# A change to a kernel

A Trainium2 kernel in raw Bass. Each change is traced through the code before it is run; then its result is given, and at the end why.

## The inputs

From the reference program:

~~~python
kernel_name = 'mk_xattn_seq_d1_seqx_r4_64a91f'
~~~

The reference program's inputs, by name, type and shape:

~~~text
x: float32 [16, 112, 320]
ctx_2048: float32 [16, 375, 512]
fside_S_0: float32 [112]
L0_xattn_W_q: float32 [320, 320]
L0_xattn_W_k: float32 [512, 320]
L0_xattn_W_v: float32 [512, 320]
L0_xattn_W_k_ip: float32 [512, 320]
L0_xattn_W_v_ip: float32 [512, 320]
L0_xattn_W_out: float32 [320, 320]
L0_xattn_b_out: float32 [320]
~~~

## The kernel

This version passes the check below. Parts that the changes do not touch are left out, as marked.

~~~python
import concourse.bass as bass
from concourse import mybir
from concourse.alu_op_type import AluOpType as ALU
from contextlib import ExitStack
F32 = mybir.dt.float32
F16 = mybir.dt.float16
ACT = mybir.ActivationFunctionType
AX = mybir.AxisListType
B, S, C = 16, 112, 320
T, E = 375, 512
NIP = 4
TX = T - NIP
H = 20
DH = C // H
P = 128
EC = E // P
CC = (C + P - 1) // P
# ... lines 18 to 20 left out
TROWS = [min(TC, TX - i * TC) for i in range(NT)]
VW = DH + 1 + NIP
NB = 18
# ... lines 24 to 29 left out
META = 1 + NIP
EPS = 1e-12
SEM_SCALE = 0.5
W_UP = 64.0
G_DOWN = 1.0 / 64.0
Q_SCALE = DH ** -0.5
# ... lines 36 to 43 stand in the diff
NL = 4
WHOLE = (PIECE_Q, PIECES_K[-1], PIECE_TURN_G)
MAKE_STEP, TAKE_STEP = {}, {}
# ... lines 47 to 50 left out
NX = EC + 1
PIECES_TEXT, PIECE_X = tuple(range(EC)), EC
SPLIT_STEP = {2: 0, 4: 1, 7: 2, 9: 3, 11: 4}
POOL_LATER = 2
POOL_PIECES = (2, 3, PIECE_X)
DVE_PIECES = tuple(k for k in range(NX) if k not in POOL_PIECES)
# ... lines 57 to 75 left out
T_PAD = NT * P
K_PITCH = T_PAD
OWN_ROW, EXTRA_ROW, ROW_STEP = (0, 1, 4, 5), (2, 3, 6, 7), 8
def part(a, k):
# ... lines 80 to 87 left out
def place(a, k):
    return START_ORDER.index(k) if a.n == 0 else k
def channels(j):
    return P if j < CC - 1 else CR
class Batch:
    def __init__(self, n, odd, pair):
        self.n, self.odd, self.pair = n, odd, pair
    def next(self):
        return Batch(self.n + 1, 1 - self.odd, self.pair + self.odd)
    def last(self):
        return Batch(self.n - 1, 1 - self.odd, self.pair - (1 - self.odd))
def build(nc, x, x_t, ctx_t, ip, ip_t, mask, w_q, w_k, w_v, w_k_ip, w_v_ip, w_out, b_out, out):
# ... lines 100 to 105 left out
    with stack:
        def sb(name, shape, dt=F32):
            return stack.enter_context(nc.sbuf_tensor(name, shape, dt))
        def ps(name, shape):
            return stack.enter_context(nc.psum_tensor(name, shape, F32))
        def sem(name):
            return stack.enter_context(nc.semaphore(name))
        ident = sb("ident", [P, P])
# ... lines 114 to 117 left out
        wq_sb = sb("wq_sb", [P, CC, CC * P])
        wo_sb = sb("wo_sb", [P, CC, C])
        wq_hi = sb("wq_hi", [P, CC, CC * P], F16)
        wq_lo = sb("wq_lo", [P, CC, CC * P], F16)
        wo_hi = sb("wo_hi", [P, CC, C], F16)
        wo_lo = sb("wo_lo", [P, CC, C], F16)
        w_raw = sb("w_raw", [P, EC, 4, C])
        w_hi = sb("w_hi", [P, EC, 2, C], F16)
        w_lo = sb("w_lo", [P, EC, 2, C], F16)
        wk_last = sb("wk_last", [P, EC, 2, CR], F16)
        ip_rows = sb("ip_rows", [B * NIP, E])
        ip_sq = sb("ip_sq", [B * NIP, E])
        ip_norm = sb("ip_norm", [B * NIP, 4])
        minus_half = sb("minus_half", [P, H])
        ip_diag = sb("ip_diag", [B * NIP, B * NIP])
        ip_inv = sb("ip_inv", [S, NIP, B])
# ... lines 134 to 139 stand in the diff
        x_sb = [sb(f"x_sb{i}", [S, C]) for i in range(2)]
        xt_sb = [sb(f"xt_sb{i}", [P, CC, S]) for i in range(2)]
        x_bias = [sb(f"x_bias{i}", [S, C]) for i in range(2)]
        text_hi = [sb(f"text_hi{i}", [P, EC, T_PAD], F16) for i in range(2)]
        text_lo = [sb(f"text_lo{i}", [P, EC, T_PAD], F16) for i in range(2)]
        x_hi = sb("x_hi", [P, CC, S], F16)
        x_lo = sb("x_lo", [P, CC, S], F16)
        k_hi = sb("k_hi", [P, CC, K_PITCH], F16)
# ... lines 148 to 152 left out
        q_st = [sb(f"q_st{i}", [P, NB, P], F16) for i in range(2)]
# ... lines 154 to 171 left out
        fexp = sb("fexp", [S, H, NIP])
        fprob = sb("fprob", [S, H, NIP])
        fprob_T = sb("fprob_T", [H * NIP, S])
        text_out = sb("text_out", [S, C])
# ... lines 176 to 178 left out
        out_sb = sb("out_sb", [S, C])
        ps_score = [ps(f"ps_score{i}", [P, 512]) for i in range(2)]
        ps_pT = ps("ps_pT", [P, 512])
        ps_gram = [ps(f"ps_gram{i}", [P, 512]) for i in range(2)]
# ... lines 183 to 188 stand in the diff
        s_xt = [sem(f"s_xt{i}") for i in range(2)]
        s_ctx0 = [sem(f"s_ctx0_{e}") for e in range(EC)]
        s_vip_out, s_vip_in = sem("s_vip_out"), sem("s_vip_in")
        s_kst = [sem(f"s_kst{i}") for i in range(2)]
        s_qst = [sem(f"s_qst{i}") for i in range(2)]
        s_first = sem("s_first")
        s_k_out, s_q_out = ([sem(f"s_{n}_out{i}") for i in range(2)] for n in "kq")
        s_move_out, s_moved, s_store = sem("s_move_out"), sem("s_moved"), sem("s_store")
        s_zero, s_const, s_stack, s_wsplit_hi, s_wsplit_lo = (sem(n) for n in ("s_zero", "s_const", "s_stack", "s_wsplit_hi", "s_wsplit_lo"))
        s_wk_last = sem("s_wk_last")
        s_pool_set, s_fill, s_ipsq, s_ipdiag = sem("s_pool_set"), sem("s_fill"), sem("s_ipsq"), sem("s_ipdiag")
        s_setup_pe, s_setup_ev = sem("s_setup_pe"), sem("s_setup_ev")
        s_prep, s_prep_hi, s_prep_lo, s_part_lo = sem("s_prep"), sem("s_prep_hi"), sem("s_prep_lo"), sem("s_part_lo")
        s_split_hi, s_split_lo, s_split_pool = sem("s_split_hi"), sem("s_split_lo"), sem("s_split_pool")
        s_xbias, s_kip = sem("s_xbias"), sem("s_kip")
        s_score, s_low, s_prob = sem("s_score"), sem("s_low"), sem("s_prob")
        s_ip_score = sem("s_ip_score")
        s_pT, s_pT_hi, s_pT_lo = sem("s_pT"), sem("s_pT_hi"), sem("s_pT_lo")
        s_prob_16, s_dual = sem("s_prob_16"), sem("s_dual")
        s_gram, s_val, s_quad, s_half = sem("s_gram"), sem("s_val"), sem("s_quad"), sem("s_half")
        s_early = sem("s_early")
        s_vals, s_chain, s_soft, s_rn = sem("s_vals"), sem("s_chain"), sem("s_soft"), sem("s_rn")
        s_fin_exp, s_attn_hi = sem("s_fin_exp"), sem("s_attn_hi")
        s_text_out, s_fin, s_fin_ev = sem("s_text_out"), sem("s_fin"), sem("s_fin_ev")
        SETUP_BANKS = (ps_prep[0], ps_gram[0], ps_gram[1])
        block = stack.enter_context(nc.Block())
        def reached(eng, s, value):
            if not (isinstance(value, int) and value <= 0):
                eng.wait_ge(s, value)
# ... lines 218 to 221 left out
        def load_rows(eng, dst, src, s):
            eng.dma_start(dst[:, 0:CC - 1, 0:C], src[0:(CC - 1) * P, :].rearrange("(c p) n -> p c n", p=P)).then_inc(s, 16)
            eng.dma_start(dst[0:CR, CC - 1, 0:C], src[(CC - 1) * P:C, :]).then_inc(s, 16)
        def load_context_weight(eng, i):
            eng.dma_start(w_raw[:, :, i, :], (w_k, w_v, w_k_ip, w_v_ip)[i].rearrange("(c p) n -> p c n", p=P)).then_inc(s_w[i], 16)
        def q_to_dram(eng, a, hl):
            eng.dma_start(q_bounce[a.odd, hl].rearrange("(c p) s -> p c s", p=P), (q_hi, q_lo)[hl][:, :, :]).then_inc(s_q_out[hl], 16)
        def k_to_dram(eng, a, hl, c0=0, c1=CC):
            eng.dma_start(k_bounce[a.odd, hl, c0 * P:c1 * P].rearrange("(c p) t -> p c t", p=P), (k_hi, k_lo)[hl][:, c0:c1, :]).then_inc(s_k_out[hl], 16)
        def stack_q(eng, a, term, s):
            src, p0 = q_bounce[a.odd, term // 2], OWN_ROW[term]
            eng.dma_start(q_st[a.odd][p0:P:ROW_STEP, :, 0:S], src[0:NB * DH].rearrange("(t p) s -> p t s", p=DH)).then_inc(s, 16)
        def stack_q_extra(eng, a, term, e, s):
            p0, c0 = EXTRA_ROW[term], (NB + e) * DH - (CC - 1) * P
            eng.dma_start(q_st[a.odd][p0:P:ROW_STEP, e * XP:(e + 1) * XP, S:P],
                          (q_hi, q_lo)[term // 2][c0:c0 + DH, CC - 1, :].rearrange("p (j c) -> p j c", c=XR)).then_inc(s, 16)
        def stack_k(eng, a, term, s, t0=0, t1=NB):
            src, p0 = k_bounce[a.odd, term % 2], OWN_ROW[term]
            eng.dma_start(k_st[a.odd][p0:P:ROW_STEP, t0:t1, :], src[t0 * DH:t1 * DH].rearrange("(t p) s -> p t s", p=DH)).then_inc(s, 16)
        def stack_k_extra(eng, a, term, e, s):
            p0, c0 = EXTRA_ROW[term], (NB + e) * DH - (CC - 1) * P
            eng.dma_start(k_st[a.odd][p0:P:ROW_STEP, e * XP:(e + 1) * XP, :],
                          (k_hi, k_lo)[term % 2][c0:c0 + DH, CC - 1, :].unsqueeze(1).to_broadcast([DH, XP, K_PITCH])).then_inc(s, 16)
# ... lines 245 to 252 left out
        def _(sp):
            def load_ctx(a):
                sp.wait_ge(s_split_hi, NX * (a.n - 1) + PIECES_TEXT[-1] + 1)
                sp.wait_ge(s_split_lo, len(DVE_PIECES) * a.n)
                sp.wait_ge(s_split_pool, len(POOL_PIECES) * a.n - 1)
                sp.dma_start(ctx_sb[:, :, :], ctx_t[a.n, :, :].rearrange("(c p) t -> p c t", p=P)).then_inc(s_ctx, 16)
            def load_xt(a):
                reached(sp, s_split_hi, NX * (a.n - 1))
                reached(sp, s_split_pool, len(POOL_PIECES) * (a.n - 1))
                sp.dma_start(xt_sb[a.odd][:, 0:CC - 1, :], x_t[a.n, 0:(CC - 1) * P, :].rearrange("(c p) s -> p c s", p=P)).then_inc(s_xt[a.odd], 16)
                sp.dma_start(xt_sb[a.odd][0:CR, CC - 1, :], x_t[a.n, (CC - 1) * P:C, :]).then_inc(s_xt[a.odd], 16)
# ... lines 264 to 266 left out
            def bounce_q(a):
                if a.n >= 2:
                    sp.wait_ge(s_qst[a.odd], stacked_q(a.last().last()))
                sp.wait_ge(s_prep_hi, NM * a.n + place(a, PIECE_Q) + 1)
                q_to_dram(sp, a, 0)
                sp.wait_ge(s_prep_lo, NM * a.n + place(a, PIECE_Q) + 1)
                q_to_dram(sp, a, 1)
            def bring_q_extra(a, e, s):
                reached(sp, s_score, NB * (a.n - 1))
                sp.wait_ge(s_stack, 1)
                sp.wait_ge(s_prep_lo, NM * a.n + place(a, PIECE_Q) + 1)
                for term in range(4):
                    stack_q_extra(sp, a, term, e, s)
            def bring_q(a):
                for hl in range(2):
                    sp.wait_ge(s_q_out[hl], 16 * (a.n + 1))
                    for term in (2 * hl, 2 * hl + 1):
                        stack_q(sp, a, term, s_qst[a.odd])
            def bring_k_extra(a, e, s):
# ... lines 286 to 288 left out
                sp.wait_ge(s_prep_hi, NM * a.n + place(a, PIECES_K[-1]) + 1)
                sp.wait_ge(s_prep_lo, NM * a.n + place(a, PIECES_K[-1]) + 1)
                for term in (0, 2, 1, 3):
                    stack_k_extra(sp, a, term, e, s)
            def bounce_k(a, last, c0=0, c1=CC):
                if a.n >= 2:
                    sp.wait_ge(s_kst[a.odd], stacked_k(a.last().last()))
                sp.wait_ge(s_prep_hi, NM * a.n + place(a, last) + 1)
                k_to_dram(sp, a, 0, c0, c1)
                sp.wait_ge(s_prep_lo, NM * a.n + place(a, last) + 1)
                k_to_dram(sp, a, 1, c0, c1)
            def bring_k(a, s, t0=0, t1=NB, stores=2):
                for hl in range(2):
                    sp.wait_ge(s_k_out[hl], 16 * (a.n + stores))
                    for term in (hl, 2 + hl):
                        stack_k(sp, a, term, s, t0, t1)
# ... lines 305 to 310 left out
                sp.dma_start(meta_bounce.rearrange("e j p w -> p (e j) w"), meta[b.odd][S:P, 0:NBX, :]).then_inc(s_move_out, 16)
            def move_rows(b):
                sp.wait_ge(s_move_out, 32 * (b.n + 1))
# ... lines 314 to 320 stand in the diff
                sp.wait_ge(s_pool_set, 2)
                vip_view = scratch.rearrange("(n b) c -> n b c", n=NIP)
                for h in range(h0, h1):
                    sp.dma_start(vip_diag[h * NIP:(h + 1) * NIP, :, h * DH:(h + 1) * DH],
# ... lines 325 to 337 stand in the diff
            load_xt(Batch(1, 1, 0))
            load_ctx(Batch(1, 1, 0))
            sp.wait_ge(s_kip, 1)
# ... lines 341 to 349 stand in the diff
            load_rows(sp, wo_sb, w_out, s_wo)
            load_x(start)
# ... lines 352 to 382 left out
        def _(pool):
            for x_ in xt_sb:
                nc.gpsimd.memset(x_[:, CC - 1, :], 0.0)
            nc.gpsimd.memset(wq_sb[:, 0:CC - 1, C:CC * P], 0.0)
            for w_ in (wq_sb, wo_sb):
                last = nc.gpsimd.memset(w_[:, CC - 1, :], 0.0)
            last.then_inc(s_zero, 1)
            nc.gpsimd.memset(ident[:, :], 0.0).then_inc(s_fill, 1)
            pool.wait_ge(s_fill, 1)
            nc.gpsimd.affine_select(out=ident[:, :], in_=ident[:, :], compare_op=ALU.not_equal, fill=1.0,
                                    base=0, pattern=[[-1, P]], channel_multiplier=1).then_inc(s_const, 1)
            for t_ in (*text_hi, *text_lo):
                nc.gpsimd.memset(t_[:, :, T:T_PAD], 0.0)
            for k_ in (k_hi, k_lo):
                nc.gpsimd.memset(k_[:, CC - 1, :], 0.0)
                nc.gpsimd.memset(k_[:, 0:CC - 1, T:K_PITCH], 0.0)
            for t_ in (pT_hi, pT_lo):
                nc.gpsimd.memset(t_[:, :, :, S:S_PAD], 0.0)
            for t_ in (kip_hi, kip_lo):
                nc.gpsimd.memset(t_[:, CC - 1, :, :], 0.0)
            nc.gpsimd.memset(ident_16[:, :], 0.0).then_inc(s_fill, 1)
# ... lines 404 to 409 stand in the diff
            nc.gpsimd.memset(ones[:, :], 1.0)
            nc.gpsimd.memset(attn[:, C:CC * P], 0.0)
            nc.gpsimd.memset(prob[:, :, TX:T], 0.0)
# ... lines 413 to 427 stand in the diff
            def residual(a):
                pool.wait_ge(s_x[a.odd], 16 * (a.pair + 1))
# ... lines 430 to 433 left out
            def batch_k_ip(a):
                pool.wait_ge(s_kst[1 - a.odd], stacked_k(a.last()))
                if a.n == 1:
                    pool.wait_ge(s_first, 2 * FIRST)
                for k_, ip in ((k_hi, kip_hi), (k_lo, kip_lo)):
                    last = nc.gpsimd.tensor_copy(k_[:, :, TX:T], ip[:, :, :, bass.ds(a.n, 1)].rearrange("p c n a -> p c (n a)"))
                last.then_inc(s_kip, 1)
            pool.wait_ge(s_ipsq, 1)
            pool.wait_ge(s_pool_set, 1)
            nc.gpsimd.tensor_tensor(ip_norm[:, 2:3], ip_norm[:, 1:2], minus_half[0:B * NIP, 0:1], ALU.pow).then_inc(s_pool_set, 1)
# ... lines 444 to 453 stand in the diff
                pool.wait_ge(s_prob_16, g + 1)
                reached(pool, s_quad, g - 1)
                nc.gpsimd.tensor_tensor(dual[0:r, t % 2, :], prob[0:r, g % 4, 0:TX], prob_16[0:r, t % 2, :], ALU.subtract).then_inc(s_dual, 1)
# ... lines 457 to 483 left out
            def body(b, prepare, turning, finishing):
                for t in range(NB):
# ... lines 486 to 498 left out
                    if turning and SPLIT_STEP.get(t - POOL_LATER) in POOL_PIECES:
                        split_lo(b.next().next(), SPLIT_STEP[t - POOL_LATER])
            def tail(b):
                for step in range(TEXT_OUT_STEP + 1):
                    end(b.last(), step)
# ... lines 504 to 518 stand in the diff
                part = range(half0 * EC // 2, half1 * EC // 2)
                if half0 == 0:
                    reached(pe, s_prep_lo, NM * a.n + place(a, k) + 1 - len(banks))
                    reached(pe, s_fin_ev, NF * (a.n - 2) + sum(step <= at for step in FINISH_STEP))
                if (k == PIECE_Q or k in PIECES_K and a.n) and half0 == 0:
# ... lines 524 to 530 stand in the diff
                    j = PIECES_K.index(k)
# ... lines 532 to 538 stand in the diff
                        for e in part:
                            nc.tensor.matmul(bank[:, 0:TX], wk_last[:, e, :, :].rearrange("p a c -> p (a c)"), text[0][:, e, 0:TX],
                                             start=(e == 0), stop=(e == EC - 1), skip_group_check=True)
                            last = nc.tensor.matmul(bank[:, 0:TX], wk_last[:, e, :, :].rearrange("p a c -> p (a c)"), text[1][:, e, 0:TX],
                                                    start=False, stop=(e == EC - 1), skip_group_check=True)
                elif k == PIECE_Q:
                    for j in range(CC):
                        last = split3(bank[:, j * S:(j + 1) * S], lambda h_, c: (wq_hi, wq_lo)[h_][:, c, j * P:(j + 1) * P],
                                      lambda h_, c: (x_hi, x_lo)[h_][:, c, :], CC)
                elif k in PIECES_G:
                    i = PIECES_G.index(k)
                    m, n0 = TROWS[i], i * TC
                    hi, lo = text
                    if k == PIECE_TURN_G and half0 == 0:
                        g, blocks = gram_hi[a.odd], bank[:, TURNED_G:G_DIAG].bitcast(F16)
# ... lines 554 to 563 stand in the diff
                            last = nc.tensor.matmul(bank[:, c:T - n0], l[:, e, n0:n0 + P], r_[:, e, n0 + c:T],
                                                    start=(e == 0 and term == 0), stop=(e == EC - 1 and term == 2), skip_group_check=True)
                else:
                    i = PIECES_V.index(k)
                    m, n0 = TROWS[i], i * TC
                    last = split3(bank[:, 0:C], lambda h_, e: text[h_][:, e, n0:n0 + P],
                                  lambda h_, e: w[h_][:, e, 1, :], EC, part)
                if half1 == 2:
                    last.then_inc(s_prep, 1)
            def scores(b, t):
                g = NB * b.n + t
                if t == 0:
                    if b.n == 0:
                        pe.wait_ge(s_first, 2 * FIRST)
                if t == (0 if b.n else XP):
                    pe.wait_ge(s_kst[b.odd], stacked_k(b))
                    pe.wait_ge(s_qst[b.odd], stacked_q(b))
# ... lines 581 to 591 left out
            def products(b, t):
# ... lines 593 to 600 left out
                def gram_part(i):
                    hi = pT_hi[0:TROWS[i], t % 2, i, :]
# ... lines 603 to 625 left out
            def finish(f, k, made):
                bank = ps_prep[(k + 1) % 2]
                pe.wait_ge(s_prep_lo, made)
                reached(pe, s_fin_ev, NF * f.n + k)
                if k == 0:
                    pe.wait_ge(s_soft, SOFT * (f.n + 1))
                    last = nc.tensor.transpose(bank[0:H * NIP, 0:S], fprob[:, :, :].rearrange("s h n -> s (h n)"), ident[0:S, 0:S])
                elif k == 1:
                    pe.wait_ge(s_vip_in, 16 * H)
                    last = nc.tensor.matmul(bank[0:S, 0:C], fprob_T[:, :], vip_diag[:, f.n, :] if isinstance(f.n, int)
                                            else vip_diag[:, bass.ds(f.n, 1), :].rearrange("p a c -> p (a c)"), start=True, stop=True)
                elif k == 2:
# ... lines 638 to 677 stand in the diff
                last = nc.tensor.matmul(ps_prep[1][0:64, 64:64 + C], ip_T[:, e, :], w_raw[:, e, 3, :], start=(e == 0), stop=(e == EC - 1))
            last.then_inc(s_setup_pe, 1)
            transposes(start, 0)
# ... lines 681 to 703 left out
        def _(act):
            def split_hi(a, k, first=False):
# ... lines 706 to 717 left out
                last.then_inc(s_split_hi, 1)
            def make_hi(a, k, banks=ps_prep):
                bank = banks[place(a, k) % len(banks)]
                act.wait_ge(s_prep, NM * a.n + place(a, k) + 1)
                if k in PIECES_K:
                    j = PIECES_K.index(k)
                    if k == PIECES_K[-1]:
                        reached(act, s_kst[1 - a.odd], stacked_k(a.last()))
                        reached(act, s_first, 2 * FIRST if a.n == 1 else 0)
                    m = channels(j)
                    last = nc.scalar.activation(k_hi[0:m, j, 0:TX], bank[0:m, 0:TX], ACT.Copy, scale=1.0 / W_UP)
                elif k == PIECE_Q:
                    reached(act, s_qst[1 - a.odd], stacked_q(a.last()))
                    reached(act, s_first, 2 * FIRST if a.n == 1 else 0)
                    last = nc.scalar.activation(q_hi[:, :, :], bank[:, 0:CC * S].rearrange("p (c s) -> p c s", s=S),
                                                ACT.Copy, scale=-Q_SCALE / W_UP)
                elif k in PIECES_G:
                    i = PIECES_G.index(k)
                    m, n0 = TROWS[i], i * TC
                    if i == 0:
                        reached(act, s_val, NB * (a.n - 1))
                    if k == PIECE_TURN_G:
                        nc.scalar.activation(gram_hi[a.odd][:, 1, 0:TC], bank[0:TC, TURNED_G:G_DIAG].bitcast(F16)[:, 0:TC], ACT.Copy)
                    nc.scalar.activation(gram_hi[a.odd][0:m, i, n0:TX], bank[0:m, 0:TX - n0], ACT.Copy, scale=G_DOWN)
                    if i < NT - 1:
                        nc.scalar.activation(gram_2hi[0:m, i, n0 + m:TX], bank[0:m, m:TX - n0], ACT.Copy, scale=2 * G_DOWN)
                    last = nc.scalar.activation(val[a.odd][0:m, i, :, DH + 1:VW],
                                                bank[0:m, TX - n0:T - n0].unsqueeze(1).to_broadcast([m, H, NIP]), ACT.Copy, scale=G_DOWN)
                else:
                    i = PIECES_V.index(k)
                    m = TROWS[i]
                    last = nc.scalar.activation(val[a.odd][0:m, i, :, 0:DH], bank[0:m, 0:C].rearrange("p (h d) -> p h d", d=DH),
                                                ACT.Copy, scale=1.0 / W_UP)
                last.then_inc(s_prep_hi, 1)
            def exps(b, t):
# ... lines 753 to 755 left out
                nc.scalar.activation(prob[0:r, g % 4, 0:TX], ps_score[t % 2][0:r, 0:TX], ACT.Exp, bias=low[0:r, g % 4:g % 4 + 1],
                                     scale=-1.0).then_inc(s_prob, 1)
                if t == 0:
                    reached(act, s_soft, SOFT * (b.n - 2) + SOFT_ARGS)
                nc.scalar.activation(meta[b.odd][0:r, t, 1:META], ps_score[t % 2][0:r, TX:T], ACT.Copy).then_inc(s_ip_score, 1)
            def probs_hi(b, t):
# ... lines 762 to 764 left out
                nc.scalar.activation(pT_hi[:, t % 2, :, 0:r], ps_pT[0:TC, 0:NT * r].rearrange("p (c s) -> p c s", s=r), ACT.Copy).then_inc(s_pT_hi, 1)
            def halve(b, t):
# ... lines 767 to 769 left out
                nc.scalar.activation(prob_16[0:r, t % 2, :], prob[0:r, g % 4, 0:TX], ACT.Copy, scale=0.5).then_inc(s_prob_16, 1)
            def half_out(b, n):
# ... lines 772 to 776 left out
                nc.scalar.activation(raw[0:r, t0:t1, 0:w], ps_val[0:r, 0:(t1 - t0) * BW].rearrange("p (t w) -> p t w", w=BW)[:, :, 0:w],
                                     ACT.Copy).then_inc(s_half, 1)
# ... lines 779 to 782 left out
            def attn_out(f):
                act.wait_ge(s_fin, NF * f.n + 3)
                nc.scalar.activation(attn_hi[:, :, :].rearrange("p c s -> p (c s)"), ps_prep[1][:, 0:CC * S], ACT.Copy).then_inc(s_attn_hi, 1)
            def store(f):
                act.wait_ge(s_fin_ev, NF * (f.n + 1))
                act.dma_start(out[f.n, :, :], out_sb[:, :]).then_inc(s_store, 16)
            start = Batch(0, 0, 0)
            def split_weight(hi, raw, s, loads):
# ... lines 791 to 819 stand in the diff
            make_hi(start, PIECES_V[1], SETUP_BANKS)
            exps(start, 0)
            exps(start, 1)
            make_hi(start, PIECES_V[2], SETUP_BANKS)
# ... lines 824 to 854 left out
            def tail(b):
# ... lines 856 to 858 left out
                act.wait_ge(s_store, 16 * B)
            all_batches(body, tail)
        @block.vector
        def _(dve):
            def low_part(out_, psum, scale, hi):
                return nc.vector.scalar_tensor_tensor(out=out_, in0=psum, scalar=scale, in1=hi, op0=ALU.mult, op1=ALU.subtract)
            def add_part(io, psum, scale):
                return nc.vector.scalar_tensor_tensor(out=io, in0=psum, scalar=scale, in1=io, op0=ALU.mult, op1=ALU.add)
            def split_lo(a, k):
                dve.wait_ge(s_split_hi, NX * a.n + k + 1)
                if k in PIECES_TEXT:
                    hi, lo = (t[a.odd][:, k, 0:T] for t in (text_hi, text_lo))
                    last = nc.vector.tensor_tensor(lo, ctx_sb[:, k, :], hi, ALU.subtract)
                else:
                    last = nc.vector.tensor_tensor(x_lo[:, :, :], xt_sb[a.odd][:, :, :], x_hi[:, :, :], ALU.subtract)
                last.then_inc(s_split_pool if k in POOL_PIECES else s_split_lo, 1)
            def make_lo(a, k, banks=ps_prep):
                bank = banks[place(a, k) % len(banks)]
                dve.wait_ge(s_prep_hi, NM * a.n + place(a, k) + 1)
                if k in PIECES_K:
                    j = PIECES_K.index(k)
                    m = channels(j)
                    if k == PIECES_K[-1]:
                        reached(dve, s_kst[1 - a.odd], stacked_k(a.last()))
                        reached(dve, s_first, 2 * FIRST if a.n == 1 else 0)
                    last = low_part(k_lo[0:m, j, 0:TX], bank[0:m, 0:TX], 1.0 / W_UP, k_hi[0:m, j, 0:TX])
                    if k == PIECES_K[-1]:
                        last.then_inc(s_part_lo, 1)
                        dve.wait_ge(s_part_lo, part(a, k))
                        last = add_part(k_lo[0:m, j, 0:TX], bank[m:2 * m, 0:TX], 1.0 / W_UP)
                elif k == PIECE_Q:
                    reached(dve, s_qst[1 - a.odd], stacked_q(a.last()))
                    reached(dve, s_first, 2 * FIRST if a.n == 1 else 0)
                    last = low_part(q_lo[:, :, :], bank[:, 0:CC * S].rearrange("p (c s) -> p c s", s=S), -Q_SCALE / W_UP, q_hi[:, :, :])
                elif k in PIECES_G:
                    i = PIECES_G.index(k)
                    m, n0 = TROWS[i], i * TC
                    if i == 0:
                        reached(dve, s_val, NB * (a.n - 1))
                    g, gl, v = gram_hi[a.odd], gram_lo[a.odd], val[a.odd]
                    low_part(gl[0:m, i, n0:n0 + m], bank[0:m, 0:m], G_DOWN, g[0:m, i, n0:n0 + m]).then_inc(s_part_lo, 1)
                    if i < NT - 1:
                        low_part(gl[0:m, i, n0 + m:TX], bank[0:m, m:TX - n0], 2 * G_DOWN, gram_2hi[0:m, i, n0 + m:TX])
                    low_part(v[0:m, i, :, VW + DH + 1:2 * VW],
                             bank[0:m, TX - n0:T - n0].unsqueeze(1).to_broadcast([m, H, NIP]), G_DOWN, v[0:m, i, :, DH + 1:VW])
                    if k == PIECE_TURN_G:
                        nc.vector.tensor_copy(g[0:m, 2, 0:2 * TC].rearrange("p (i t) -> p i t", t=TC),
                                              bank[0:m, TURNED_G:G_DIAG].bitcast(F16)[:, P:3 * P].rearrange("p (i t) -> p i t", t=P)[:, :, 0:TC])
                    dve.wait_ge(s_part_lo, part(a, k))
                    last = add_part(gl[0:m, i, n0:n0 + m], bank[0:m, G_DIAG:G_DIAG + m], 2 * G_DOWN)
                else:
                    i = PIECES_V.index(k)
                    m = TROWS[i]
                    last = low_part(val[a.odd][0:m, i, :, VW:VW + DH], bank[0:m, 0:C].rearrange("p (h d) -> p h d", d=DH),
                                    1.0 / W_UP, val[a.odd][0:m, i, :, 0:DH])
                last.then_inc(s_prep_lo, 1)
            def minimum(b, t):
# ... lines 916 to 918 left out
                nc.vector.tensor_reduce(low[0:r, g % 4:g % 4 + 1], ps_score[t % 2][0:r, 0:TX], AX.X, ALU.min).then_inc(s_low, 1)
            def probs_lo(b, t):
                g, r = NB * b.n + t, rows(t)
                dve.wait_ge(s_pT_hi, g + 1)
                nc.vector.tensor_tensor(pT_lo[:, t % 2, :, 0:r], ps_pT[0:TC, 0:NT * r].rearrange("p (c s) -> p c s", s=r),
                                        pT_hi[:, t % 2, :, 0:r], ALU.subtract).then_inc(s_pT_lo, 1)
# ... lines 925 to 990 left out
            def finish(f, k):
                bank = ps_prep[(k + 1) % 2]
                dve.wait_ge(s_fin, NF * f.n + k + 1)
                if k == 0:
                    last = nc.vector.tensor_copy(fprob_T[:, :], bank[0:H * NIP, 0:S])
                elif k == 1:
                    dve.wait_ge(s_text_out, f.n + 1)
                    last = nc.vector.tensor_tensor(attn[:, 0:C], bank[0:S, 0:C], text_out[:, :], ALU.add)
                elif k == 2:
                    dve.wait_ge(s_attn_hi, f.n + 1)
                    hi, lo = (t[:, :, :].rearrange("p c s -> p (c s)") for t in (attn_hi, attn_lo))
                    last = nc.vector.tensor_tensor(lo, bank[:, 0:CC * S], hi, ALU.subtract)
                else:
                    reached(dve, s_store, 16 * f.n)
                    last = nc.vector.scalar_tensor_tensor(out=out_sb[:, :], in0=bank[0:S, 0:C], scalar=1.0 / W_UP, in1=x_bias[f.odd][:, :],
# ... lines 1006 to 1038 stand in the diff
                                           op0=ALU.mult, op1=ALU.add, accum_out=ip_norm[:, 0:1]).then_inc(s_chain, 1)
            dve.wait_ge(s_chain, 1)
            nc.vector.tensor_scalar(ip_norm[:, 1:2], ip_norm[:, 0:1], EPS * EPS, None, ALU.max).then_inc(s_ipsq, 1)
            make_lo(start, PIECES_G[2], SETUP_BANKS)
# ... lines 1043 to 1045 left out
            nc.vector.tensor_scalar(ip_diag[:, :], ident[0:64, 0:64], ip_norm[:, 3:4], None, ALU.mult).then_inc(s_ipdiag, 1)
            for k in PIECES_V[:2]:
                make_lo(start, k, SETUP_BANKS)
            minimum(start, 0)
            minimum(start, 1)
# ... lines 1051 to 1057 stand in the diff
            minimum(start, 2)
            def body(b, prepare, turning, finishing):
                later = 0 if prepare else SOFT_LATER
                def softly(t, place):
                    if finishing and (t - later, place) in SOFT_AT:
                        soft(b.last(), SOFT_AT[t - later, place])
                for t in range(NB):
# ... lines 1065 to 1072 left out
                        probs_lo(b.next(), 0)
                    if prepare and t in TAKE_STEP:
                        make_lo(b.next(), TAKE_STEP[t])
# ... lines 1076 to 1082 stand in the diff
                    if turning and SPLIT_STEP.get(t) in DVE_PIECES:
                        split_lo(b.next().next(), SPLIT_STEP[t])
                    for k in range(SOFT_NORMS):
# ... lines 1086 to 1113 left out
~~~

## The check

Each version is built for the chip and then run in the instruction-level simulator with its race detector on. The run must end, and the outputs must be finite and agree with the reference within bounds. A version can fail by a data race, a semaphore race, a deadlock, NaN or inf, wrong values, a read of memory that it has not written, or a refusal by the build. The simulator fills memory that was never written with NaN and refuses most reads of bytes that still belong to an earlier tile.

## Change 1, to the kernel above

~~~diff
--- before.py
+++ after.py
@@ -36,8 +36,8 @@
 NM = 10
 PIECE_Q, PIECES_K, PIECES_V, PIECES_G = 0, (2, 3, 1), (5, 7, 8), (4, 6, 9)
 PIECE_TURN_G = PIECES_G[-1]
-START_ORDER = (*PIECES_G[:2], PIECES_K[2], PIECES_K[0], PIECE_Q, PIECES_K[1], PIECES_G[2], *PIECES_V)
-WARM_UP, STAY_WARM = 9, 8
+START_ORDER = (PIECES_K[0], PIECES_K[2], PIECE_Q, PIECES_K[1], *PIECES_G, *PIECES_V)
+WARM_UP, STAY_WARM = 6, 2
 WO_STEP, FIRST_K_IP_STEP = 10, 3
 TURNED_G = 160
 G_DIAG = 384
@@ -134,6 +134,7 @@
         ip_T = sb("ip_T", [P, EC, B * NIP])
         kip_hi = sb("kip_hi", [P, CC, NIP, B], F16)
         kip_lo = sb("kip_lo", [P, CC, NIP, B], F16)
+        kip_rows = sb("kip_rows", [B * NIP, C])
         vip_rows = sb("vip_rows", [B * NIP, C])
         vip_diag = sb("vip_diag", [H * NIP, B, C])
         ctx_sb = sb("ctx_sb", [P, EC, T])
@@ -183,6 +184,8 @@
         ps_val = ps("ps_val", [P, 512])
         ps_prep = [ps(f"ps_prep{i}", [P, 512]) for i in range(2)]
         s_w = [sem(f"s_w{i}") for i in range(4)]
+        s_wk0 = [sem(f"s_wk0_{e}") for e in range(EC)]
+        s_wk_hi, s_wk_lo = sem("s_wk_hi"), sem("s_wk_lo")
         s_wq, s_wo, s_ip, s_ip_t = sem("s_wq"), sem("s_wo"), sem("s_ip"), sem("s_ip_t")
         s_small = sem("s_small")
         s_ctx, s_x = sem("s_ctx"), [sem(f"s_x{i}") for i in range(2)]
@@ -314,7 +317,7 @@
                 sp.dma_start(raw[0:S, NB:H, 0:2 * VW], raw_bounce.rearrange("e j p w -> (j p) e w")).then_inc(s_moved, 16)
                 sp.dma_start(meta[b.odd][0:S, NB:H, :], meta_bounce.rearrange("e j p w -> (j p) e w")).then_inc(s_moved, 16)
             def bring_v_ip():
-                sp.wait_ge(s_setup_ev, 4)
+                sp.wait_ge(s_setup_ev, 5)
                 sp.dma_start(scratch[:, :], vip_rows[:, :]).then_inc(s_vip_out, 16)
             def spread_v_ip(h0, h1):
                 sp.wait_ge(s_vip_out, 16)
@@ -325,13 +328,13 @@
                                  vip_view[:, :, h * DH:(h + 1) * DH]).then_inc(s_vip_in, 16)
             start = Batch(0, 0, 0)
             for e in range(EC):
+                sp.dma_start(w_raw[:, e, 0, :], w_k[e * P:(e + 1) * P, :]).then_inc(s_wk0[e], 16)
                 sp.dma_start(ctx_sb[:, e, :], ctx_t[0, e * P:(e + 1) * P, :]).then_inc(s_ctx0[e], 16)
-            load_context_weight(sp, 0)
-            sp.dma_start(ip_T[:, :, :], ip_t.rearrange("(c p) n -> p c n", p=P)).then_inc(s_ip_t, 16)
-            load_context_weight(sp, 2)
             sp.wait_ge(s_zero, 1)
             load_xt(start)
             load_rows(sp, wq_sb, w_q, s_wq)
+            sp.dma_start(ip_T[:, :, :], ip_t.rearrange("(c p) n -> p c n", p=P)).then_inc(s_ip_t, 16)
+            load_context_weight(sp, 2)
             load_context_weight(sp, 1)
             load_context_weight(sp, 3)
             sp.dma_start(ip_rows[:, :], ip[:, :]).then_inc(s_ip, 16)
@@ -341,9 +344,10 @@
             bounce_k(start, PIECES_K[0], 0, 1)
             bring_k_extra(start, 0, s_first)
             bring_k(start, s_first, 0, XP, stores=1)
+            bring_q_extra(start, 0, s_first)
+            bounce_k(start, PIECES_K[1], 1, CC)
+            bring_q_extra(start, 1, s_qst[0])
             bring_k_extra(start, 1, s_kst[0])
-            bring_q_extra(start, 1, s_qst[0])
-            bounce_k(start, PIECES_K[1], 1, CC)
             bring_k(start, s_kst[0], XP, NB)
             sp.dma_start(bias_sb[:, :], b_out.partition_broadcast(S)).then_inc(s_small, 16)
             sp.dma_start(mask_sb[:, :], mask.rearrange("(s a) -> s a", a=1)).then_inc(s_small, 16)
@@ -404,6 +408,16 @@
             pool.wait_ge(s_fill, 2)
             nc.gpsimd.affine_select(out=ident_16[:, :], in_=ident_16[:, :], compare_op=ALU.not_equal, fill=1.0,
                                     base=0, pattern=[[-1, P]], channel_multiplier=1).then_inc(s_const, 1)
+            def split_lo(a, k):
+                pool.wait_ge(s_split_hi, NX * a.n + k + 1)
+                if k in PIECES_TEXT:
+                    hi, lo = (t[a.odd][:, k, 0:T] for t in (text_hi, text_lo))
+                    last = nc.gpsimd.tensor_tensor(lo, ctx_sb[:, k, :], hi, ALU.subtract)
+                else:
+                    last = nc.gpsimd.tensor_tensor(x_lo[:, :, :], xt_sb[a.odd][:, :, :], x_hi[:, :, :], ALU.subtract)
+                last.then_inc(s_split_pool, 1)
+            for k in POOL_PIECES[:-1]:
+                split_lo(Batch(0, 0, 0), k)
             nc.gpsimd.memset(q_st[0][:, :, :], 0.0)
             nc.gpsimd.memset(k_st[0][:, NBX:NB, :], 0.0).then_inc(s_stack, 1)
             nc.gpsimd.memset(minus_half[:, :], -0.5)
@@ -413,15 +427,6 @@
             for v in val:
                 nc.gpsimd.memset(v[:, :, :, DH:DH + 1], 1.0)
                 nc.gpsimd.memset(v[:, :, :, VW + DH:VW + DH + 1], 0.0)
-            def split_lo(a, k):
-                pool.wait_ge(s_split_hi, NX * a.n + k + 1)
-                if k in PIECES_TEXT:
-                    hi, lo = (t[a.odd][:, k, 0:T] for t in (text_hi, text_lo))
-                    last = nc.gpsimd.tensor_tensor(lo, ctx_sb[:, k, :], hi, ALU.subtract)
-                else:
-                    last = nc.gpsimd.tensor_tensor(x_lo[:, :, :], xt_sb[a.odd][:, :, :], x_hi[:, :, :], ALU.subtract)
-                last.then_inc(s_split_pool, 1)
-            pool.wait_ge(s_prep, 1)
             split_lo(Batch(0, 0, 0), PIECE_X)
             nc.gpsimd.memset(q_st[1][:, :, :], 0.0)
             nc.gpsimd.memset(vip_diag[:, :, :], 0.0).then_inc(s_pool_set, 1)
@@ -444,10 +449,12 @@
             for k in POOL_PIECES:
                 split_lo(Batch(1, 1, 0), k)
             def clear_rows():
-                pool.wait_ge(s_wsplit_hi, 3)
-                pool.wait_ge(s_wsplit_lo, 3)
+                pool.wait_ge(s_wk_hi, EC)
+                pool.wait_ge(s_wk_lo, EC)
+                pool.wait_ge(s_wsplit_hi, 2)
+                pool.wait_ge(s_wsplit_lo, 2)
                 pool.wait_ge(s_wk_last, 2)
-                pool.wait_ge(s_setup_pe, 2)
+                pool.wait_ge(s_setup_pe, 3)
                 nc.gpsimd.memset(k_st[1][:, NBX:NB, :], 0.0).then_inc(s_stack, 1)
             def duals(b, t):
                 g, r = NB * b.n + t, rows(t)
@@ -504,15 +511,26 @@
             all_batches(body, tail)
         @block.tensor
         def _(pe):
-            def split3(dst, parts_l, parts_r, chunks, part=None):
+            def stay_warm(n):
+                for _ in range(n):
+                    nc.tensor.transpose(ps_val[:, 0:P], ident[:, :], ident[:, :])
+            def split3(dst, parts_l, parts_r, chunks, part=None, first=False):
                 n, total = 0, 3 * chunks
                 for c in range(chunks):
+                    if first:
+                        own = [d for d in range(c + 1) if d in DVE_PIECES]
+                        pe.wait_ge(s_wk_lo, c + 1)
+                        pe.wait_ge(s_split_lo, len(own))
+                        reached(pe, s_split_pool, c + 1 - len(own))
                     for a, b_ in ((0, 0), (0, 1), (1, 0)):
                         if part is None or c in part:
                             last = nc.tensor.matmul(dst, parts_l(a, c), parts_r(b_, c), start=(n == 0), stop=(n == total - 1))
                         n += 1
+                    if first and c < chunks - 1:
+                        stay_warm(STAY_WARM)
                 return last
             w = (w_hi, w_lo)
+            start = Batch(0, 0, 0)
             def make(a, k, banks=ps_prep, half0=0, half1=2, at=0):
                 bank = banks[place(a, k) % len(banks)]
                 text = (text_hi[a.odd], text_lo[a.odd])
@@ -524,7 +542,7 @@
                     pe.wait_ge(s_split_pool, len(POOL_PIECES) * (a.n + 1))
                     pe.wait_ge(s_split_lo, len(DVE_PIECES) * (a.n + 1))
                 if a.n == 1 and place(a, k) == 1 and half0 == 0:
-                    pe.wait_ge(s_setup_ev, 4)
+                    pe.wait_ge(s_setup_ev, 5)
                 if k == PIECE_TURN_G and half0 == 0:
                     pe.wait_ge(s_prep_hi, NM * a.n + place(a, PIECES_G[1]) + 1)
                 if k in PIECES_K:
@@ -532,7 +550,7 @@
                     m = channels(j)
                     if j < CC - 1:
                         last = split3(bank[:, 0:TX], lambda h_, e: w[h_][:, e, 0, j * P:(j + 1) * P],
-                                      lambda h_, e: text[h_][:, e, 0:TX], EC, part)
+                                      lambda h_, e: text[h_][:, e, 0:TX], EC, part, place(start, k) == 0 and a.n == 0)
                     else:
                         if isinstance(a.n, int) and a.n == 0:
                             pe.wait_ge(s_wk_last, 2)
@@ -554,10 +572,6 @@
                         for n, (r0, c0) in enumerate(((0, 1), (0, 2), (1, 2))):
                             nc.tensor.transpose(blocks[0:TROWS[c0], n * P:n * P + TC], g[:, r0, c0 * TC:c0 * TC + TROWS[c0]], ident_16[0:TC, 0:TC])
                     for e in part:
-                        if a.n == 0 and i == 0:
-                            own = [d for d in range(e + 1) if d in DVE_PIECES]
-                            pe.wait_ge(s_split_lo, len(own))
-                            reached(pe, s_split_pool, e + 1 - len(own))
                         nc.tensor.matmul(bank[:, G_DIAG:G_DIAG + m], hi[:, e, n0:n0 + P], lo[:, e, n0:n0 + m],
                                          start=(e == 0), stop=(e == EC - 1), skip_group_check=True)
                         for term, l, r_, c in ((0, hi, hi, 0), (1, hi, lo, m), (2, lo, hi, m)):
@@ -638,40 +652,38 @@
                     for c in range(CC):
                         last = nc.tensor.transpose(bank[:, c * S:(c + 1) * S], attn[:, c * P:(c + 1) * P], ident[0:S, 0:S])
                 else:
-                    pe.wait_ge(s_wsplit_lo, 4)
+                    pe.wait_ge(s_wsplit_lo, 3)
                     last = split3(bank[0:S, 0:C], lambda h_, c: (attn_hi, attn_lo)[h_][:, c, :],
                                   lambda h_, c: (wo_hi, wo_lo)[h_][:, c, :], CC)
                 last.then_inc(s_fin, 1)
-            start = Batch(0, 0, 0)
             pe.wait_ge(s_const, 1)
-            for _ in range(WARM_UP):
-                nc.tensor.transpose(ps_val[:, 0:P], ident[:, :], ident[:, :])
-            pe.wait_ge(s_const, 2)
-            for k in PIECES_G[:2]:
+            stay_warm(WARM_UP)
+            for k in (PIECES_K[0], PIECES_K[2]):
                 make(start, k, SETUP_BANKS)
-            for _ in range(STAY_WARM):
-                nc.tensor.transpose(ps_val[:, 0:P], ident[:, :], ident[:, :])
             pe.wait_ge(s_ip_t, 16)
             pe.wait_ge(s_w[2], 16)
-            for j in range(CC):
-                for e in range(EC):
-                    last = nc.tensor.matmul(ps_prep[1][0:channels(j), j * 64:(j + 1) * 64], w_raw[:, e, 2, j * P:j * P + channels(j)],
-                                            ip_T[:, e, :], start=(e == 0), stop=(e == EC - 1))
+            for e in range(EC):
+                last = nc.tensor.matmul(ps_prep[1][0:B * NIP, 0:C], ip_T[:, e, :], w_raw[:, e, 2, :], start=(e == 0), stop=(e == EC - 1))
             last.then_inc(s_setup_pe, 1)
             pe.wait_ge(s_wsplit_lo, 1)
-            for k in (PIECES_K[2], PIECES_K[0]):
+            make(start, PIECE_Q, SETUP_BANKS)
+            pe.wait_ge(s_setup_ev, 1)
+            for j in range(CC):
+                last = nc.tensor.transpose(ps_prep[1][0:channels(j), C + j * 64:C + (j + 1) * 64], kip_rows[:, j * P:j * P + channels(j)],
+                                           ident[0:B * NIP, 0:B * NIP])
+            last.then_inc(s_setup_pe, 1)
+            make(start, PIECES_K[1], SETUP_BANKS)
+            pe.wait_ge(s_const, 2)
+            for k in PIECES_G:
                 make(start, k, SETUP_BANKS)
             pe.wait_ge(s_wsplit_lo, 2)
-            for k in (PIECE_Q, PIECES_K[1], PIECES_G[2]):
-                make(start, k, SETUP_BANKS)
-            pe.wait_ge(s_wsplit_lo, 3)
             for k in PIECES_V[:2]:
                 make(start, k, SETUP_BANKS)
             scores(start, 0)
             scores(start, 1)
             make(start, PIECES_V[2], SETUP_BANKS)
             pe.wait_ge(s_ipdiag, 1)
-            pe.wait_ge(s_setup_ev, 2)
+            pe.wait_ge(s_setup_ev, 3)
             nc.tensor.matmul(ps_prep[1][0:S, 0:64], ones[:, :], ip_diag[:, :], start=True, stop=True)
             pe.wait_ge(s_w[3], 16)
             for e in range(EC):
@@ -791,29 +803,28 @@
                 act.wait_ge(s, 16 * loads)
                 nc.scalar.activation(hi, raw, ACT.Copy, scale=W_UP).then_inc(s_wsplit_hi, 1)
             for k in PIECES_TEXT:
+                act.wait_ge(s_wk0[k], 16)
+                nc.scalar.activation(w_hi[:, k, 0, :], w_raw[:, k, 0, :], ACT.Copy, scale=W_UP).then_inc(s_wk_hi, 1)
                 split_hi(start, k, first=True)
-            split_weight(w_hi[:, :, 0, :], w_raw[:, :, 0, :], s_w[0], 1)
             nc.scalar.activation(wk_last[:, :, 0, :], w_raw[:, :, 0, C - CR:C], ACT.Copy, scale=W_UP).then_inc(s_wk_last, 1)
-            for k in PIECES_G[:2]:
-                make_hi(start, k, SETUP_BANKS)
+            make_hi(start, PIECES_K[0], SETUP_BANKS)
+            split_weight(wq_hi[:, :, :], wq_sb[:, :, :], s_wq, 2)
             split_hi(start, PIECE_X)
-            split_weight(wq_hi[:, :, :], wq_sb[:, :, :], s_wq, 2)
+            make_hi(start, PIECES_K[2], SETUP_BANKS)
             split_weight(w_hi[:, :, 1, :], w_raw[:, :, 1, :], s_w[1], 1)
-            for k in (PIECES_K[2], PIECES_K[0], PIECE_Q):
-                make_hi(start, k, SETUP_BANKS)
+            make_hi(start, PIECE_Q, SETUP_BANKS)
             act.wait_ge(s_prep_hi, place(start, PIECE_Q) + 1)
             q_to_dram(act, start, 0)
             act.wait_ge(s_prep_lo, place(start, PIECE_Q) + 1)
             q_to_dram(act, start, 1)
+            make_hi(start, PIECES_K[1], SETUP_BANKS)
+            make_hi(start, PIECES_G[0], SETUP_BANKS)
             act.wait_ge(s_stack, 1)
-            for term in range(4):
-                stack_q_extra(act, start, term, 0, s_first)
-            make_hi(start, PIECES_K[1], SETUP_BANKS)
             for hl in range(2):
                 act.wait_ge(s_q_out[hl], 16)
                 for term in (2 * hl, 2 * hl + 1):
                     stack_q(act, start, term, s_first)
-            make_hi(start, PIECES_G[2], SETUP_BANKS)
+                make_hi(start, PIECES_G[1 + hl], SETUP_BANKS)
             make_hi(start, PIECES_V[0], SETUP_BANKS)
             for k in range(NX):
                 split_hi(Batch(1, 1, 0), k)
@@ -1006,33 +1017,37 @@
                                                           op0=ALU.mult, op1=ALU.add)
                 last.then_inc(s_fin_ev, 1)
             start = Batch(0, 0, 0)
-            for k in PIECES_TEXT:
-                split_lo(start, k)
             def split_weight(n, lo, raw, hi):
                 dve.wait_ge(s_wsplit_hi, n + 1)
                 low_part(lo, raw, W_UP, hi).then_inc(s_wsplit_lo, 1)
-            split_weight(0, w_lo[:, :, 0, :], w_raw[:, :, 0, :], w_hi[:, :, 0, :])
+            for k in PIECES_TEXT:
+                dve.wait_ge(s_wk_hi, k + 1)
+                low_part(w_lo[:, k, 0, :], w_raw[:, k, 0, :], W_UP, w_hi[:, k, 0, :]).then_inc(s_wk_lo, 1)
+                if k in DVE_PIECES:
+                    split_lo(start, k)
             low_part(wk_last[:, :, 1, :], w_raw[:, :, 0, C - CR:C], W_UP, w_hi[:, :, 0, C - CR:C]).then_inc(s_wk_last, 1)
-            for k in PIECES_G[:2]:
-                make_lo(start, k, SETUP_BANKS)
+            make_lo(start, PIECES_K[0], SETUP_BANKS)
+            split_weight(0, wq_lo[:, :, :], wq_sb[:, :, :], wq_hi[:, :, :])
+            make_lo(start, PIECES_K[2], SETUP_BANKS)
             dve.wait_ge(s_setup_pe, 1)
+            nc.vector.tensor_copy(kip_rows[:, :], ps_prep[1][0:B * NIP, 0:C]).then_inc(s_setup_ev, 1)
+            dve.wait_ge(s_setup_pe, 2)
             for m, c0, c1 in ((P, 0, CC - 1), (CR, CC - 1, CC)):
-                last = nc.vector.tensor_copy(kip_hi[0:m, c0:c1, :, :].rearrange("p c n b -> p (c n b)"), ps_prep[1][0:m, c0 * 64:c1 * 64])
+                last = nc.vector.tensor_copy(kip_hi[0:m, c0:c1, :, :].rearrange("p c n b -> p (c n b)"), ps_prep[1][0:m, C + c0 * 64:C + c1 * 64])
             last.then_inc(s_setup_ev, 1)
-            dve.wait_ge(s_setup_ev, 1)
+            dve.wait_ge(s_setup_ev, 2)
             for m, c0, c1 in ((P, 0, CC - 1), (CR, CC - 1, CC)):
-                last = nc.vector.tensor_tensor(kip_lo[0:m, c0:c1, :, :].rearrange("p c n b -> p (c n b)"), ps_prep[1][0:m, c0 * 64:c1 * 64],
+                last = nc.vector.tensor_tensor(kip_lo[0:m, c0:c1, :, :].rearrange("p c n b -> p (c n b)"), ps_prep[1][0:m, C + c0 * 64:C + c1 * 64],
                                                kip_hi[0:m, c0:c1, :, :].rearrange("p c n b -> p (c n b)"), ALU.subtract)
             last.then_inc(s_setup_ev, 1)
-            dve.wait_ge(s_setup_ev, 2)
+            dve.wait_ge(s_setup_ev, 3)
             for k_, ip_ in ((k_hi, kip_hi), (k_lo, kip_lo)):
                 last = nc.vector.tensor_copy(k_[:, :, TX:T], ip_[:, :, :, 0])
             last.then_inc(s_kip, 1)
-            split_weight(1, wq_lo[:, :, :], wq_sb[:, :, :], wq_hi[:, :, :])
-            for k in (PIECES_K[2], PIECES_K[0]):
-                make_lo(start, k, SETUP_BANKS)
-            split_weight(2, w_lo[:, :, 1, :], w_raw[:, :, 1, :], w_hi[:, :, 1, :])
-            for k in (PIECE_Q, PIECES_K[1]):
+            make_lo(start, PIECE_Q, SETUP_BANKS)
+            split_weight(1, w_lo[:, :, 1, :], w_raw[:, :, 1, :], w_hi[:, :, 1, :])
+            make_lo(start, PIECES_K[1], SETUP_BANKS)
+            for k in PIECES_G[:2]:
                 make_lo(start, k, SETUP_BANKS)
             dve.wait_ge(s_ip, 16)
             nc.vector.tensor_tensor_reduce(out=ip_sq[:, :], in0=ip_rows[:, :], in1=ip_rows[:, :], scale=1.0, scalar=0.0,
@@ -1051,7 +1066,7 @@
             for k in DVE_PIECES:
                 split_lo(Batch(1, 1, 0), k)
             make_lo(start, PIECES_V[2], SETUP_BANKS)
-            dve.wait_ge(s_setup_pe, 2)
+            dve.wait_ge(s_setup_pe, 3)
             nc.vector.tensor_copy(ip_inv[:, :, :].rearrange("s n b -> s (n b)"), ps_prep[1][0:S, 0:64]).then_inc(s_setup_ev, 1)
             nc.vector.tensor_copy(vip_rows[:, :], ps_prep[1][0:64, 64:64 + C]).then_inc(s_setup_ev, 1)
             probs_lo(start, 0)
@@ -1076,7 +1091,7 @@
                     if finishing and t in FINISH_STEP:
                         finish(b.last(), FINISH_STEP[t])
                     if b.n == 0 and t == WO_STEP:
-                        split_weight(3, wo_lo[:, :, :], wo_sb[:, :, :], wo_hi[:, :, :])
+                        split_weight(2, wo_lo[:, :, :], wo_sb[:, :, :], wo_hi[:, :, :])
                     softly(t, 1)
                     quadratic(b, t)
                     softly(t, 2)
~~~

### Trace

1. The diff in order.
- Constants: `START_ORDER` becomes K0, K2, Q, K1, G0, G1, G2, V0, V1, V2 (pieces 2, 1, 0, 3, 4, 6, 9, 5, 7, 8); warm-up counts fall.
- New SBUF `kip_rows` [64, 320] fp32; new semaphores `s_wk0[4]`, `s_wk_hi`, `s_wk_lo`.
- SP: the `s_setup_ev` threshold goes 4 to 5; `w_k` loads per chunk; loads are reordered; `bring_q_extra(start, 0, s_first)` moves here from ACT.
- Pool: text pieces 2 and 3 of batch 0 are split here; `pool.wait_ge(s_prep, 1)` goes; `clear_rows` thresholds change.
- PE: `stay_warm`, `first` in `split3`, G waits removed, new set-up order, IP keys made as rows and then transposed in `ps_prep[1]`.
- ACT and DVE: new order, per-chunk weight split, renumbered `split_weight`, `s_setup_pe` and `s_setup_ev`.

2. Piece counts. EC=4, so NX=5 and `PIECE_X`=4; `POOL_PIECES`=(2,3,4), `DVE_PIECES`=(0,1). In `first`, chunk 0 waits wk_lo 1, split_lo 1. Chunk 1 waits 2 and 2. Chunk 2 adds split_pool 1; chunk 3 has wk_lo 4, split_lo 2, split_pool 2. DVE increments `s_split_lo` only for 0 and 1, and Pool increments `s_split_pool` for 2, then 3, then X, so each threshold names its own chunk. `s_wk_lo` follows `s_wk_hi`, and a low split follows its high split, so every operand of K0 is covered.

3. Do G0, K1 and K2 lose cover because the G waits went? K0 now runs first on PE and waited for all four text chunks. K2 also has `pe.wait_ge(s_wk_last, 2)`. K1 reads the same `w` and `text` K0 waited for. Covered.

4. Pool memset `k_[:, CC - 1, :]` against ACT's K2 write `k_hi[0:m, j, 0:TX]`: formerly PE waited `s_const` 2 before any piece, but now that wait comes after K1. Is the memset still ordered? Pool issues these memsets, then the `ident_16` fill and `s_fill` 2 wait, then `split_lo` of 2 and 3. PE's K0 cannot finish until `s_split_pool` is 2, and ACT waits on `s_prep`. The chain rests on a later Pool instruction standing for earlier ones. The Trainium skill's GPSIMD page warns that consecutive Pool instructions are no barrier between cores, but each core runs its own share in order and an instruction completes only when all eight cores have drained, so a later completion implies the earlier shares finished. The same chain orders the `kip_hi` memset before DVE's write.

5. Removed `pool.wait_ge(s_prep, 1)`. It preceded X's split and the memsets of `q_st[1]` and `vip_diag`. X's split waits `s_split_hi` 5; ACT reaches that increment after `make_hi(start, PIECES_K[0])`, which waits `s_prep` 1. The condition survives indirectly.

6. Banks: K0 b0, K2 b1, Q b2, K1 b0, G0 b1, G1 b2, G2 b0, V0 b1, V1 b2, V2 b0. `reached(pe, s_prep_lo, place + 1 - 3)`: K1 waits 1, G0 2, G1 3, G2 4, V2 7. DVE makes K0, K2, Q, K1, G0, G1, G2 in that order, so each value frees the right bank. `stay_warm` writes `ps_val`, a bank apart from the open group in `ps_prep[0]`, so by the PSUM page's zero-region rule no bits of K0 are cleared. No engine reads `ps_val` then.

7. IP keys. The matmul out is `ps_prep[1][0:64, 0:320]`: lhsT [128,64], rhs [128,320], four chunks, one bank. DVE copies it to `kip_rows` (ev 1). PE waits ev 1 and transposes [64,128], [64,128], [64,64] into columns 320:384, 384:448, 448:512; 512 is the bank's last column. DVE waits `s_setup_pe` 2 and reads 320:448 on 128 partitions and 448:512 on 64. All bytes are written; fp32 dtypes agree. Value order is unchanged, since row index (n b) becomes the 64 columns. `kip_lo` makes ev 3, and PE waits 3 before overwriting with `ip_diag`. `ip_inv` is 4 and `vip_rows` 5, agreeing with both 5s. `s_setup_pe` gives 1, 2, then vip 3, matching DVE and `clear_rows`.

8. `s_wsplit_hi/lo` now count wq 1, wv 2, wo 3. PE waits 1 before Q, 2 before V, 3 in finish; DVE uses n = 0, 1, 2 in ACT's order. `clear_rows` adds `s_wk_hi` and `s_wk_lo` 4. `s_w[0]` has no increment left; its printed wait was ACT's removed split, replaced by `s_wk0[k]`.

9. Does the new order wedge?
- ACT K0 needs PE, which needs DVE's and Pool's early splits; these need ACT's text loop only.
- wq's split needs SP's load after `s_zero`, Pool's early increment.
- PE Q needs wsplit_lo 1 (DVE after K0) and split_pool 3 (X, after ACT's X split), then ev 1, which DVE gives after K2 and `s_setup_pe` 1. K1 needs prep_lo 1.
- DVE then takes `s_setup_pe` 2, kip and Q.
- ACT's `s_stack` needs only Pool after its splits and memsets.
- G2's turn waits prep_hi of G1, done by ACT after its own Q dumps land.
- SP waits `s_kip` only after issuing every load PE needs.

No cycle.

10. SP transfers. `bounce_k(K0)` waits prep 1, with `s_kip` covering columns TX:T. `bring_q_extra` waits `s_stack` and prep_lo 3, Q's place plus one. `bounce_k(K1, 1, CC)` waits 4, which covers K2 as well. Four `s_first` transfers moved queue; their number is the same, and printed waits use the total `2 * FIRST`. `load_ctx(Batch 1)` waits hi 4, lo 2, pool 2: all readers of `ctx_sb`.

11. `part(a, k)` is left out. DVE now makes the `s_part_lo` increments as K2, G0, G1, G2. The former start order was already not the natural order, so a count following `place` adapts; the lines cannot be checked. Space: `kip_rows` adds 1280 bytes per partition and the total cannot be formed.

12. Weighing: the riskiest new access is ACT's early K2 write over Pool-cleared `k_hi`, held by `reached(pe, s_split_pool, c + 1 - len(own))`. No printed line yields a race, cycle or unwritten read. What remains is the unseen `part`, the space total and hidden counters, so a pass is forecast.

Verdict before the run: it passes the check (chance of passing: 78 in 100).

### Result

The version passed the check. It also gave the right result on a Trainium2 chip.

## Why change 1 passed

A near version failed with a data race:

~~~text
RaceCondition: Single-core race (core 0)
WRITE(k_hi) without proper synchronization with prior op WRITE(k_hi) which is Pool instruction #20, but this WRITE is only synchronized with Pool instructions through #19.
Prior Instruction I-1275 :  PL Memset out=[dt.float16@k_hi_set+768:[[1152, 128], [1, 384]]] mode=Const constant=0 
Current Instruction I-12287 : ACT Activation wait:S[s_prep]>=2 out=[dt.float16@k_hi_set+768:[[1152, 64], [1, 371]]] in=[dt.float32@ps_gram0_set:[[512, 64], [1, 371]], 0, 0.015625, 0] func=ActivationFunctionType.Copy  update:S[s_prep_hi]++1
~~~

From that version to this one:

~~~diff
--- before.py
+++ after.py
@@ -398,15 +398,4 @@
             for t_ in (*text_hi, *text_lo):
                 nc.gpsimd.memset(t_[:, :, T:T_PAD], 0.0)
-            nc.gpsimd.memset(q_st[0][:, :, :], 0.0)
-            def split_lo(a, k):
-                pool.wait_ge(s_split_hi, NX * a.n + k + 1)
-                if k in PIECES_TEXT:
-                    hi, lo = (t[a.odd][:, k, 0:T] for t in (text_hi, text_lo))
-                    last = nc.gpsimd.tensor_tensor(lo, ctx_sb[:, k, :], hi, ALU.subtract)
-                else:
-                    last = nc.gpsimd.tensor_tensor(x_lo[:, :, :], xt_sb[a.odd][:, :, :], x_hi[:, :, :], ALU.subtract)
-                last.then_inc(s_split_pool, 1)
-            for k in POOL_PIECES[:-1]:
-                split_lo(Batch(0, 0, 0), k)
             for k_ in (k_hi, k_lo):
                 nc.gpsimd.memset(k_[:, CC - 1, :], 0.0)
@@ -420,4 +409,15 @@
             nc.gpsimd.affine_select(out=ident_16[:, :], in_=ident_16[:, :], compare_op=ALU.not_equal, fill=1.0,
                                     base=0, pattern=[[-1, P]], channel_multiplier=1).then_inc(s_const, 1)
+            def split_lo(a, k):
+                pool.wait_ge(s_split_hi, NX * a.n + k + 1)
+                if k in PIECES_TEXT:
+                    hi, lo = (t[a.odd][:, k, 0:T] for t in (text_hi, text_lo))
+                    last = nc.gpsimd.tensor_tensor(lo, ctx_sb[:, k, :], hi, ALU.subtract)
+                else:
+                    last = nc.gpsimd.tensor_tensor(x_lo[:, :, :], xt_sb[a.odd][:, :, :], x_hi[:, :, :], ALU.subtract)
+                last.then_inc(s_split_pool, 1)
+            for k in POOL_PIECES[:-1]:
+                split_lo(Batch(0, 0, 0), k)
+            nc.gpsimd.memset(q_st[0][:, :, :], 0.0)
             nc.gpsimd.memset(k_st[0][:, NBX:NB, :], 0.0).then_inc(s_stack, 1)
             nc.gpsimd.memset(minus_half[:, :], -0.5)
~~~

The version holds because Pool's `split_lo` for pieces 2 and 3 of batch 0 comes after `nc.gpsimd.memset(k_[:, CC - 1, :], 0.0)`. PE begins with K0, and `reached(pe, s_split_pool, c + 1 - len(own))` requires 2 at chunk 3. K2 follows on PE, and ACT's `act.wait_ge(s_prep, ...)` at 2 precedes `k_hi[0:m, j, 0:TX]`. That write is therefore ordered after the memset.

The near version issued the splits before the memset. The same wait then covered Pool only up to the splits, likely its #19, while the memset was #20. The message names the pair: the Memset at `k_hi_set+768`, 384 columns on 128 partitions, and the ACT Activation waiting for `s_prep` 2, with 64 partitions, 371 columns and `ps_gram0_set`. Offset 768 is 2 x 384, the last chunk, which is K2's.

In the kernel before the change, `pe.wait_ge(s_const, 2)` preceded every piece on PE and covered the memset. The change moves that wait behind K1, so the position of the splits now carries the order.

The deciding rule comes from the message: a write must be synchronised with Pool instructions through the earlier Pool write (here the wait on the later splits does it), and a wait on an earlier Pool instruction does not cover a later one.

The trace in hindsight. The forecast was right. Step 4 decided it: it noticed that `pe.wait_ge(s_const, 2)` had moved behind K1 and closed the gap with `s_split_pool` 2 from splits issued after the memset. The near run confirms that this order matters.

Step 9 is false in one detail: "done by ACT after its own Q dumps land". G1 is made in the `hl` = 0 pass, after `s_q_out[0]` only; `s_q_out[1]` is awaited after it, before G2. Its "every load PE needs" holds for the pieces made in set-up, but not for all of PE's work: `load_rows(sp, wo_sb, w_out, s_wo)` comes after the `s_kip` wait, and PE's last `finish` step needs its split through `pe.wait_ge(s_wsplit_lo, 3)`. No cycle follows, since no printed step towards `s_kip` needs `w_out`.

Step 11 rested on left-out lines: `part` and the space total. The pass settles both doubts for this version, since it built and ran with correct values.

To carry over. When a change moves a consumer-side wait later, list the initialising memsets it covered and check for each that a remaining wait names the memset itself or a Pool compute instruction or drain issued after it. Moving a Pool signal ahead of a memset removes that cover even though the wait itself is unchanged.
